# A change to a kernel

A Trainium2 kernel in raw Bass for eight cores. Each change is traced through the code before it is run; then its result is given, and at the end why.

## The inputs

From the reference program:

~~~python
kernel_name = 'mk_decoder_preln_d2_seqx_r4_1bd807'
~~~

The reference program's inputs, by name, type and shape, before any split over the cores:

~~~text
x: float32 [8, 256, 256]
ctx_1024: float32 [8, 77, 256]
mask_1x1xSxS2_fk1: float32 [1, 1, 256, 77]
L0_attn_w_qkv: float32 [768, 256]
L0_attn_b_qkv: float32 [768]
L0_attn_qn_w: float32 [16]
L0_attn_kn_w: float32 [16]
L0_attn_w_proj: float32 [256, 256]
L0_attn_b_proj: float32 [256]
L0_xattn_Wq: float32 [256, 256]
L0_xattn_Wk: float32 [256, 256]
L0_xattn_Wv: float32 [256, 256]
L0_xattn_gq: float32 [16]
L0_xattn_bq: float32 [16]
L0_xattn_gk: float32 [16]
L0_xattn_bk: float32 [16]
L0_xattn_Wo: float32 [256, 256]
L0_xattn_bo: float32 [256]
L0_ffn_centroids: float32 [16, 256]
L0_ffn_expert_biases: float32 [16]
L0_ffn_Wr: float32 [16, 256, 256]
L0_ffn_br: float32 [16, 256]
L0_ffn_Ws: float32 [2, 256, 256]
L0_ffn_bs: float32 [2, 256]
L1_attn_Wq: float32 [256, 256]
L1_attn_bq: float32 [256]
L1_attn_Wk: float32 [256, 256]
L1_attn_bk: float32 [256]
L1_attn_Wv: float32 [256, 256]
L1_attn_bv: float32 [256]
L1_attn_Wo: float32 [256, 256]
L1_attn_bo: float32 [256]
L1_attn_head_mask: float32 [16]
L1_xattn_wq_w: float32 [256, 256]
L1_xattn_wq_b: float32 [256]
L1_xattn_wk_w: float32 [256, 256]
L1_xattn_wk_b: float32 [256]
L1_xattn_wv_w: float32 [256, 256]
L1_xattn_wv_b: float32 [256]
L1_xattn_dense_w: float32 [256, 256]
L1_xattn_dense_b: float32 [256]
L1_ffn_sim_matrix: float32 [256, 8]
L1_ffn_gates: float32 [8]
L1_ffn_q_proj: float32 [8, 256, 128]
L1_ffn_k_proj: float32 [8, 256, 128]
L1_ffn_v_proj: float32 [8, 256, 128]
L1_ffn_o_proj: float32 [8, 128, 256]
~~~

## The kernel

This version passes the check below. Parts that the changes do not touch are left out, as marked.

~~~python
import numpy as np
from contextlib import ExitStack, contextmanager
import concourse.bass as bass
from concourse import mybir
# ... lines 5 to 11 stand in the diff
CORES = 8
S, C = 256, 256
SK = 77
H, DH = 16, 16
P = 128
T = S // P
CT = C // P
PARTS = 6
ROWS = PARTS * DH
HG = 4
G = H // HG
LN_EPS = 1e-5
RMS_EPS = 1e-6
SCALE = DH ** -0.5
N_ROUTED, N_ATTN = 16, 8
TILES_OF = (slice(0, 1), slice(1, 3))
# ... lines 28 to 34 stand in the diff
def wait_apart(engine):
    engine.nop(nofuse=True)
@contextmanager
def layer_block_of(nc, signals):
    with nc.Block() as block:
        yield block
    nc.clear_and_free_semaphores(signals)
    nc.all_engine_barrier()
def tile(t):
    return slice(t * P, (t + 1) * P)
def heads(g):
    return slice(g * HG, (g + 1) * HG)
Q_HIGH, K_HIGH = 0, 2
BOTH_HIGH = 2
BOTH_MIDDLE = 5
Q_MIDDLE, K_MIDDLE = 4, 1
Q_LOW, K_LOW = 3, 0
FIRST_MAXIMA, LEAD = 6, 8
def maxima_after(h):
    return range(max(FIRST_MAXIMA, h + LEAD - 1 if h else 0), min(h + LEAD, H))
def of_both(parts, t, q_block, k_block):
    v = parts[:, t, 0, :, q_block, :]
    return bass.AP(v.tensor, v.offset, [v.ap[0], (H * ROWS + (k_block - q_block) * DH, 2)] + list(v.ap[1:]))
def self_attention(nc, shared, name, wqkv, bqkv, wo, keys, gains=None, opening=None, wait_weights=None, wait_late=None, start_others=None):
    x = shared.x
    q_stack, k_stack = shared.q_stack, shared.k_stack
    with ExitStack() as ctx:
        def sb(n, shape, dt=fp32):
            return ctx.enter_context(nc.sbuf_tensor(f"{name}_{n}", shape, dt))
# ... lines 64 to 66 left out
        def signal(n):
            signals.append(nc.alloc_semaphore(f"{name}_{n}"))
            return signals[-1]
# ... lines 70 to 290 left out
        def _(act):
            def xn_transposed(t):
                act.wait_ge(xn_t_in_psum, t + 1)
                nc.scalar.activation(xn_t[:, :, tile(t)], xn_bank[t], ACT.Copy).then_inc(xn_t_done, 1)
# ... lines 295 to 303 left out
            def high(t):
                act.wait_ge(qk_ready, t + 1)
                for which, block in enumerate((Q_HIGH, K_HIGH)):
                    nc.scalar.activation(parts[:, t, which, :, block:block + 3, :],
                                         qk[:, t, which].rearrange("p (h d) -> p h d", d=DH).unsqueeze(2).broadcast_to([P, H, 3, DH]), ACT.Copy)\
                        .then_inc(high_done, 1)
            def middle_again(t):
                act.wait_ge(middle_done, t + 1)
                nc.scalar.activation(of_both(parts, t, Q_MIDDLE, K_MIDDLE), of_both(parts, t, BOTH_MIDDLE, BOTH_MIDDLE), ACT.Copy)\
                    .then_inc(middle_again_done, 1)
            def copy_k_stack(g):
                act.wait_ge(k_stack_in_psum, g + 1)
                nc.scalar.activation(k_stack[0:ROWS, heads(g), :], stack_view[0][0:ROWS], ACT.Copy).then_inc(k_stack_done, 1)
            def max_transposed(g):
                act.wait_ge(max_t_in_psum, g + 1)
                nc.scalar.activation(q_stack[ROWS:ROWS + 2 * HG, heads(g), :],
                                     max_t_view[g % 2].unsqueeze(1).broadcast_to([2 * HG, HG, S]), ACT.Copy).then_inc(max_t_done, 1)
# ... lines 321 to 358 left out
        def _(dve):
# ... lines 360 to 376 left out
            def split_rest(t):
# ... lines 378 to 380 left out
                nc.vector.tensor_tensor(rest_t, qk[:, t].rearrange(by_head, d=DH), of_both(parts, t, BOTH_HIGH, BOTH_HIGH), ALU.subtract)\
# ... lines 382 to 385 left out
                nc.vector.tensor_tensor(of_both(parts, t, Q_LOW, K_LOW), rest_t, of_both(parts, t, BOTH_MIDDLE, BOTH_MIDDLE), ALU.subtract)\
# ... lines 387 to 399 left out
            def max_parts(g):
# ... lines 401 to 403 left out
                nc.vector.tensor_tensor(neg_max_parts[:, :, g, 1], neg_max[:, :, heads(g)], neg_max_parts[:, :, g, 0], ALU.subtract)\
# ... lines 405 to 423 left out
            for t in range(T):
                nc.vector.tensor_scalar(xn[:, t], x[:, t, :], mean_var[:, t, 0:1], rstd[:, t:t + 1], ALU.subtract, ALU.mult)\
# ... lines 426 to 468 left out
class ContextKeys:
    def __init__(self, nc, shared, name, wkv, bkv=None, gain=None, offset=None, wq=None, wait=None):
        self.wait = wait
# ... lines 472 to 482 left out
    def copy(self, act, bank):
        act.wait_ge(self.in_psum, 1)
        self.nc.scalar.activation(self.shared.ctx_kv[0:SK, :], bank[0:SK, :], ACT.Copy).then_inc(self.copied, 1)
    def prepare(self, pool):
# ... lines 487 to 515 left out
        if self.wq is not None:
# ... lines 517 to 519 left out
            step(ops.tensor_tensor(wq, wq, shared.wq_sums[:, :].unsqueeze(2).broadcast_to([P, CT * H, DH]), ALU.subtract))
# ... lines 521 to 524 left out
        else:
# ... lines 526 to 528 left out
            step(ops.tensor_tensor(k, k, per_head(sums), ALU.subtract))
# ... lines 530 to 538 left out
            for part in range(C_ROWS):
                step(ops.tensor_copy(parts[:, :, ROWS + part], sums))
                if part + 1 < C_ROWS:
                    step(ops.tensor_tensor(sums, sums, parts[:, :, ROWS + part], ALU.subtract))
# ... lines 543 to 546 left out
        step(ops.tensor_tensor(k, k, block(BOTH_HIGH)[:, :, 0], ALU.subtract))
        for middle in (BOTH_MIDDLE, K_MIDDLE):
            step(ops.tensor_copy(block(middle)[:, :, 0], k))
        ops.tensor_tensor(block(K_LOW)[:, :, 0], k, block(BOTH_MIDDLE)[:, :, 0], ALU.subtract).then_inc(self.parts_done, 1)
# ... lines 551 to 560 left out
    def copy_stack(self, act, banks):
        for n in range(2):
            act.wait_ge(self.stack_in_psum, n + 1)
            self.nc.scalar.activation(self.shared.ctx_stack[0:self.rows, n * H // 2:(n + 1) * H // 2, :],
                                      self.stack_view(banks, n)[0:self.rows, :, 0:SK], ACT.Copy).then_inc(self.stack_done, 1)
def cross_attention(nc, shared, name, keys, wq, wo, bq=None, mask=None, at_end=None):
# ... lines 567 to 569 left out
    with ExitStack() as ctx:
        def sb(n, shape, dt=fp32):
            return ctx.enter_context(nc.sbuf_tensor(f"{name}_{n}", shape, dt))
# ... lines 573 to 575 left out
        def signal(n):
            signals.append(nc.alloc_semaphore(f"{name}_{n}"))
            return signals[-1]
# ... lines 579 to 776 left out
        def _(act):
            def xn_transposed(t):
                act.wait_ge(xn_t_in_psum, t + 1)
                nc.scalar.activation(xn_t[:, :, tile(t)], xn_bank[t], ACT.Copy).then_inc(xn_t_done, 1)
# ... lines 781 to 788 left out
            def high(t):
                act.wait_ge(q_done, t + 1)
                nc.scalar.activation(parts[:, t, :, Q_HIGH:Q_HIGH + 3, :], q[:, t].unsqueeze(2).broadcast_to([P, H, 3, DH]), ACT.Copy)\
                    .then_inc(high_done, 1)
            def copy_stack(g):
                act.wait_ge(stack_in_psum, g + 1)
                nc.scalar.activation(q_stack[0:ROWS, heads(g), :], stack_view[g % 2][0:ROWS], ACT.Copy).then_inc(even_stack_done, 1)
# ... lines 796 to 834 left out
        def _(dve):
# ... lines 836 to 845 left out
            def split_rest(t):
                dve.wait_ge(high_done, t + 1)
                nc.vector.tensor_tensor(rest[:, t], q[:, t], parts[:, t, :, Q_HIGH, :], ALU.subtract).then_inc(rest_done, 1)
# ... lines 849 to 852 left out
                nc.vector.tensor_tensor(parts[:, t, :, Q_LOW, :], rest[:, t], parts[:, t, :, Q_MIDDLE, :], ALU.subtract).then_inc(low_done, 1)
# ... lines 854 to 882 left out
            for t in range(T):
                nc.vector.tensor_scalar(xn[:, t], x[:, t, :], mean_var[:, t, 0:1], rstd[:, t:t + 1], ALU.subtract, ALU.mult)\
# ... lines 885 to 912 left out
                    copy_attn(g)
            for t in range(T):
                dve.wait_ge(out_in_psum, t + 1)
                nc.vector.tensor_tensor(x[:, t, :], out_bank[t], x[:, t, :], ALU.add).then_inc(x_done, 1)
            dve.wait_ge(x_done, T)
BANKS = 4
def shared_and_routed_experts(nc, shared, name, centroids, bias, wr, ws, wb):
    x = shared.x
    PAIRS = N_ROUTED // 2
    USES = PAIRS * T
    w_pair = [wr[:, :, 2 * n:2 * n + 2, :].rearrange("p a e c -> p a (e c)") for n in range(PAIRS)]
    with ExitStack() as ctx:
        def sb(n, shape, dt=fp32):
            return ctx.enter_context(nc.sbuf_tensor(f"{name}_{n}", shape, dt))
        def ps(n, shape, dt=fp32):
            return ctx.enter_context(nc.psum_tensor(f"{name}_{n}", shape, dt))
        signals = []
        def signal(n):
            signals.append(nc.alloc_semaphore(f"{name}_{n}"))
            return signals[-1]
        stats = sb("stats", [P, T, 6])
        mean_var = sb("mean_var", [P, T, 2])
        var_eps = sb("var_eps", [P, T])
# ... lines 936 to 945 stand in the diff
        neg_top = sb("neg_top", [P, T])
        exps = sb("exps", [P, T, N_ROUTED])
        total = sb("total", [P, T])
        recip = sb("recip", [P, T])
        softmax = sb("softmax", [P, T, N_ROUTED + 6])
        top = sb("top", [P, T, 8])
        best_two = sb("best_two", [P, T, 8])
        others = sb("others", [P, T, N_ROUTED + 6])
        gates = sb("gates", [P, T, 32])
        gates_t = sb("gates_t", [32, S])
        acc = un
        expert_bank = [ps(f"expert_bank{n}", [P, 2 * C]) for n in range(BANKS)]
        u_t_bank = [expert_bank[BANKS - T + t][:, 0:C].rearrange("p (c s) -> p c s", c=CT) for t in range(T)]
        logits_bank = ps("logits_bank", [P, T, N_ROUTED])
        gates_bank = ps("gates_bank", [32, S])
        shared_bank = ps("shared_bank", [P, T, C])
        constants_done = signal("constants_done")
        stats_done = signal("stats_done")
        moments_done = signal("moments_done")
        var_eps_done = signal("var_eps_done")
        rstd_done = signal("rstd_done")
# ... lines 967 to 976 stand in the diff
        logits_done = signal("logits_done")
        neg_top_done = signal("neg_top_done")
        exps_done = signal("exps_done")
        recip_done = signal("recip_done")
        softmax_done = signal("softmax_done")
        top_done = signal("top_done")
        best_two_done = signal("best_two_done")
        others_done = signal("others_done")
        gates_done = signal("gates_done")
        gates_t_in_psum = signal("gates_t_in_psum")
        gates_t_done = signal("gates_t_done")
        shared_in_psum = signal("shared_in_psum")
        expert_in_psum = signal("expert_in_psum")
        shared_added = signal("shared_added")
        first_added = signal("first_added")
        pair_added = signal("pair_added")
        block = ctx.enter_context(layer_block_of(nc, signals))
        @block.gpsimd
        def _(pool):
            constants = 0
            def constant(place, value):
                nonlocal constants
                constants += 1
                nc.gpsimd.memset(place, value).then_inc(constants_done, 1)
                pool.wait_ge(constants_done, constants)
            def low(pair):
                pool.wait_ge(w_high_done, pair + 1)
                nc.gpsimd.tensor_tensor(w_low[:, pair], w_pair[pair], w_high[:, pair].bitcast(fp32), ALU.subtract).then_inc(w_low_done, 1)
# ... lines 1005 to 1012 left out
            for pair in range(1, PAIRS):
                low(pair)
            pool.wait_ge(w_low_done, PAIRS)
        @block.tensor
        def _(pe):
            def transpose_u(t):
                pe.wait_ge(u_done, t + 1)
                for c in range(CT):
                    last = nc.tensor.transpose(u_t_bank[t][:, c, :], un[:, t, tile(c)], shared.ident[:, :])
                last.then_inc(u_t_in_psum, 1)
            def route():
                pe.wait_ge(u_t_done, T)
                for t in range(T):
                    for c in range(CT):
                        last = nc.tensor.matmul(logits_bank[:, t, :], u_t[:, c, tile(t)], centroids[:, c, :], start=(c == 0), stop=(c == CT - 1))
# ... lines 1028 to 1033 left out
            def shared_experts():
                for t in range(T):
                    for c in range(CT):
                        nc.tensor.matmul(shared_bank[:, t, :], u_t[:, c, tile(t)], ws[:, c, :], start=(t == 0 and c == 0), stop=False)
# ... lines 1038 to 1042 left out
            def experts(n):
                pair, t = n // T, n % T
                if n >= BANKS:
                    pe.wait_ge(pair_added, n - BANKS + 1)
                pe.wait_ge(u_high_done, t + 1)
                pe.wait_ge(w_high_done, pair + 1)
                products = ((u_high, w_high), (u_low, w_high), (u_high, w_low))
                for k, (u_part, w_part) in enumerate(products):
                    if k == 1:
                        pe.wait_ge(u_low_done, t + 1)
                    if k == 2:
                        pe.wait_ge(w_low_done, pair + 1)
                    for c in range(CT):
                        last = nc.tensor.matmul(expert_bank[n % BANKS][:, :], u_part[:, c, tile(t)], w_part[:, pair, c, :],
                                                start=(k == 0 and c == 0), stop=(k == len(products) - 1 and c == CT - 1))
                last.then_inc(expert_in_psum, 1)
            shared.keep_warm(expert_bank[0][:, 0:S], f"{name}_norm")
            for t in range(T):
                transpose_u(t)
            route()
            shared_experts()
            for n in range(USES):
                experts(n)
                if n == 1:
                    transpose_gates()
                if n == 2:
# ... lines 1069 to 1107 stand in the diff
                    .then_inc(logits_done, 1)
                dve.wait_ge(logits_done, 1)
                nc.vector.tensor_reduce(neg_top[:, :], logits[:, :, :], AX.X, ALU.max, negate=True).then_inc(neg_top_done, 1)
            def gate():
                dve.wait_ge(exps_done, T)
                nc.vector.reciprocal(recip[:, :], total[:, :]).then_inc(recip_done, 1)
                dve.wait_ge(recip_done, 1)
                dve.wait_ge(constants_done, 4)
                for t in range(T):
                    nc.vector.tensor_scalar(softmax[:, t, 0:N_ROUTED], exps[:, t, :], recip[:, t:t + 1], None, ALU.mult).then_inc(softmax_done, 1)
                for t in range(T):
                    dve.wait_ge(softmax_done, t + 1)
                    wait_apart(dve)
                    nc.vector.max(top[:, t, :], softmax[:, t, :]).then_inc(top_done, 1)
                dve.wait_ge(top_done, T)
                nc.vector.tensor_copy(best_two[:, :, 0:2], top[:, :, 0:2]).then_inc(best_two_done, 1)
                dve.wait_ge(best_two_done, 1)
                wait_apart(dve)
                for t in range(T):
                    nc.vector.match_replace(others[:, t, :], best_two[:, t, :], softmax[:, t, :], 0.0).then_inc(others_done, 1)
                dve.wait_ge(others_done, T)
                nc.vector.tensor_tensor(gates[:, :, 0:N_ROUTED], softmax[:, :, 0:N_ROUTED], others[:, :, 0:N_ROUTED], ALU.subtract)\
                    .then_inc(gates_done, 1)
            def add_u(t):
                nc.vector.tensor_tensor(acc[:, t, :], x[:, t, :], un[:, t, :], ALU.add).then_inc(shared_added, 1)
            def add_shared(t):
                dve.wait_ge(shared_in_psum, 1)
                dve.wait_ge(shared_added, t + 1)
                nc.vector.tensor_tensor(acc[:, t, :], shared_bank[:, t, :], acc[:, t, :], ALU.add).then_inc(shared_added, 1)
            def add_experts(n):
                e, t = 2 * (n // T), n % T
                dve.wait_ge(expert_in_psum, n + 1)
                for k in range(2):
                    if k == 1:
                        dve.wait_ge(first_added, n + 1)
                    elif n < T:
                        dve.wait_ge(shared_added, T + t + 1)
                    else:
                        dve.wait_ge(pair_added, n - T + 1)
                    dst = x[:, t, :] if n >= USES - T and k == 1 else acc[:, t, :]
                    nc.vector.scalar_tensor_tensor(dst, expert_bank[n % BANKS][:, k * C:(k + 1) * C], gates[:, t, e + k:e + k + 1],
                                                   acc[:, t, :], ALU.mult, ALU.add).then_inc((first_added, pair_added)[k], 1)
            for t in range(T):
                nc.vector.bn_stats(stats[:, t], x[:, t, :]).then_inc(stats_done, 1)
            for t in range(T):
                dve.wait_ge(stats_done, t + 1)
                wait_apart(dve)
# ... lines 1155 to 1168 stand in the diff
            dve.wait_ge(u_t_in_psum, T)
# ... lines 1170 to 1183 stand in the diff
def attention_of_experts(nc, shared, name, sim, gate, wqkv, wo, causal, store, wait_weights):
    x = shared.x
    with ExitStack() as ctx:
        def sb(n, shape, dt=fp32):
            return ctx.enter_context(nc.sbuf_tensor(f"{name}_{n}", shape, dt))
        def ps(n, shape, dt=fp32):
            return ctx.enter_context(nc.psum_tensor(f"{name}_{n}", shape, dt))
        signals = []
        def signal(n):
            signals.append(nc.alloc_semaphore(f"{name}_{n}"))
            return signals[-1]
        stats = sb("stats", [P, T, 6])
        mean_var = sb("mean_var", [P, T, 2])
        var_eps = sb("var_eps", [P, T])
        rstd = sb("rstd", [P, T])
        un = sb("un", [P, T, C])
        un_sq = sb("un_sq", [P, T, C])
        norm_sq = sb("norm_sq", [P, T])
# ... lines 1202 to 1211 stand in the diff
        sim_norm = sb("sim_norm", [P, N_ATTN])
        logits = sb("logits", [P, T, N_ATTN + 6])
        active = sb("active", [P, T, N_ATTN])
        n_active = sb("n_active", [P, T])
        inactive = sb("inactive", [P, T])
        top = sb("top", [P, T, 8])
        best_two = sb("best_two", [P, T, 8])
        others = sb("others", [P, T, N_ATTN + 6])
        fallback = sb("fallback", [P, T, N_ATTN])
        experts = sb("experts", [P, T, N_ATTN])
        gated = sb("gated", [P, T, N_ATTN])
        absent = sb("absent", [P, T, N_ATTN])
        gated_used = sb("gated_used", [P, T, N_ATTN])
        masked_logits = sb("masked_logits", [P, T, N_ATTN])
        neg_top = sb("neg_top", [P, T])
        route_exps = sb("route_exps", [P, T, N_ATTN])
        route_total = sb("route_total", [P, T])
        route_recip = sb("route_recip", [P, T])
        weights = sb("weights", [P, T, N_ATTN])
        out_weights = sb("out_weights", [P, T, N_ATTN])
        qkv = sb("qkv", [P, T, 3, P])
        qk_t = sb("qk_t", [P, 2, S])
        scores = sb("scores", [P, 3, P])
        neg_max = sb("neg_max", [P, T])
# ... lines 1236 to 1241 left out
        ring = [ps(f"ring{n}", [P, 4 * P]) for n in range(RING)]
        qk_t_bank = ps("qk_t_bank", [P, 2, S])
        route_bank = ps("route_bank", [P, 4, P])
        scores_bank = ps("scores_bank", [P, 4, P])
        attn_bank = ps("attn_bank", [P, 2, S])
        logits_bank = route_bank[:, 0, 0:T * N_ATTN].rearrange("p (t e) -> p t e", t=T)
        sim_bank = route_bank[:, 1, 0:N_ATTN]
        u_t_bank = [ring[RING - T + t][:, 0:C].rearrange("p (c s) -> p c s", c=CT) for t in range(T)]
        exps_t_bank = route_bank[:, 0:3, :]
        constants_done = signal("constants_done")
        sim_sq_done = signal("sim_sq_done")
        sim_sq_in_psum = signal("sim_sq_in_psum")
        sim_norm_sq_done = signal("sim_norm_sq_done")
        sim_norm_done = signal("sim_norm_done")
        sim_done = signal("sim_done")
        gate_done = signal("gate_done")
        stats_done = signal("stats_done")
        moments_done = signal("moments_done")
        var_eps_done = signal("var_eps_done")
        rstd_done = signal("rstd_done")
        u_done = signal("u_done")
        sq_done = signal("sq_done")
        norm_eps_done = signal("norm_eps_done")
# ... lines 1265 to 1274 stand in the diff
        logits_done = signal("logits_done")
        active_done = signal("active_done")
        n_active_done = signal("n_active_done")
        inactive_done = signal("inactive_done")
        top_done = signal("top_done")
        best_two_done = signal("best_two_done")
        others_done = signal("others_done")
        fallback_done = signal("fallback_done")
        experts_done = signal("experts_done")
        gated_done = signal("gated_done")
        absent_done = signal("absent_done")
        gated_used_done = signal("gated_used_done")
        masked_logits_done = signal("masked_logits_done")
        neg_top_done = signal("neg_top_done")
        route_exps_done = signal("route_exps_done")
        route_recip_done = signal("route_recip_done")
        weights_done = signal("weights_done")
        ring_filled = signal("ring_filled")
        ring_used = signal("ring_used")
        qk_t_in_psum = signal("qk_t_in_psum")
        qk_t_done = signal("qk_t_done")
        scores_in_psum = signal("scores_in_psum")
        scores_done = signal("scores_done")
# ... lines 1298 to 1306 left out
        PAIRS = N_ATTN // 2
        PROJECTED = T * N_ATTN
        def expert_of(t, i):
            return i if t == 0 else (PLAIN + i) % N_ATTN
        def whole(i):
            return wqkv[:, :, expert_of(1, i), :, :].rearrange("p a n d -> p a (n d)")
        block = ctx.enter_context(layer_block_of(nc, signals))
        @block.sync
        def _(sp):
            for t in range(T):
                sp.wait_ge(ring_used, PROJECTED + PAIRS * (t + 1))
                store(sp, t)
        @block.gpsimd
        def _(pool):
# ... lines 1321 to 1332 left out
            def low(i):
                pool.wait_ge(w_high_done, i + 1)
                nc.gpsimd.tensor_tensor(w_low[:, i], whole(i), w_high[:, i].bitcast(fp32), ALU.subtract).then_inc(w_low_done, 1)
# ... lines 1336 to 1348 left out
        @block.tensor
        def _(pe):
            def sim_norms():
                pe.wait_ge(sim_sq_done, 1)
                for c in range(CT):
                    last = nc.tensor.matmul(sim_bank, shared.ones[:, :], sim_sq[:, c, :], start=(c == 0), stop=(c == CT - 1))
                last.then_inc(sim_sq_in_psum, 1)
            def transpose_u(t):
                pe.wait_ge(u_done, t + 1)
                for c in range(CT):
                    last = nc.tensor.transpose(u_t_bank[t][:, c, :], un[:, t, tile(c)], shared.ident[:, :])
                last.then_inc(u_t_in_psum, 1)
            def route():
                pe.wait_ge(u_t_done, T)
                pe.wait_ge(sim_done, 1)
                for t in range(T):
                    for c in range(CT):
                        last = nc.tensor.matmul(logits_bank[:, t, :], u_t[:, c, tile(t)], sim[:, c, :], start=(c == 0), stop=(c == CT - 1))
                last.then_inc(logits_in_psum, 1)
            def project(t, i):
                use = t * N_ATTN + i
                bank = ring[use % RING][:, 0:3 * P]
                if use >= RING:
                    pe.wait_ge(ring_used, use - RING + 1)
                if t == 0 and i < PLAIN:
                    pe.wait_ge(u_t_done, t + 1)
                    for c in range(CT):
                        last = nc.tensor.matmul(bank, u_t[:, c, tile(t)], wqkv[:, c, expert_of(t, i), :, :].rearrange("p n d -> p (n d)"),
                                                start=(c == 0), stop=(c == CT - 1))
                else:
                    split = i if t == 1 else i - PLAIN
                    pe.wait_ge(u_high_done, t + 1)
                    pe.wait_ge(w_high_done, split + 1)
                    products = ((u_high, w_high), (u_low, w_high), (u_high, w_low))
                    for k, (u_part, w_part) in enumerate(products):
                        if k == 1:
                            pe.wait_ge(u_low_done, t + 1)
                        if k == 2:
                            pe.wait_ge(w_low_done, split + 1)
                        for c in range(CT):
                            last = nc.tensor.matmul(bank, u_part[:, c, tile(t)], w_part[:, split, c, :],
                                                    start=(k == 0 and c == 0), stop=(k == len(products) - 1 and c == CT - 1))
                last.then_inc(ring_filled, 1)
            def transpose_qk(t):
                pe.wait_ge(ring_used, N_ATTN * (t + 1))
                if t == 1:
                    pe.wait_ge(qk_t_done, 1)
                for which in range(2):
                    last = nc.tensor.transpose(qk_t_bank[:, which, tile(t)], qkv[:, t, which, :], shared.ident[:, :])
                last.then_inc(qk_t_in_psum, 1)
            def attend(t):
                pe.wait_ge(qk_t_done, t + 1)
# ... lines 1401 to 1422 left out
            def output(t, pair):
                use = PROJECTED + t * PAIRS + pair
                pe.wait_ge(attn_done, t + 1)
                pe.wait_ge(ring_used, use - RING + 1)
                nc.tensor.matmul(ring[use % RING][:, :], attn_t[:, tile(t)], wo[:, 2 * pair:2 * pair + 2, :].rearrange("p a c -> p (a c)"),
# ... lines 1428 to 1456 left out
            for pair in range(PAIRS):
                output(1, pair)
        @block.scalar
        def _(act):
            def square(t):
                act.wait_ge(u_done, t + 1)
                nc.scalar.activation(un_sq[:, t, :], un[:, t, :], ACT.Square, accum_out=norm_sq[:, t:t + 1]).then_inc(sq_done, 1)
            def copy_u_t(t):
                act.wait_ge(u_t_in_psum, t + 1)
                nc.scalar.activation(u_t[:, :, tile(t)], u_t_bank[t], ACT.Copy).then_inc(u_t_done, 1)
            def exponentials_of_routes():
                act.wait_ge(neg_top_done, 1)
                for t in range(T):
                    nc.scalar.activation(route_exps[:, t, :], masked_logits[:, t, :], ACT.Exp, bias=neg_top[:, t:t + 1],
                                         accum_out=route_total[:, t:t + 1]).then_inc(route_exps_done, 1)
            def copy_qk_t(t):
                act.wait_ge(qk_t_in_psum, t + 1)
                nc.scalar.activation(qk_t[:, :, tile(t)], qk_t_bank[:, :, tile(t)], ACT.Copy).then_inc(qk_t_done, 1)
            def exponentials(t):
                act.wait_ge(max_done, t + 1)
                nc.scalar.activation(exps[:, TILES_OF[t], :], scores[:, TILES_OF[t], :], ACT.Exp, bias=neg_max[:, t:t + 1],
                                     accum_out=total[:, t:t + 1]).then_inc(exps_done, 1)
            def copy_exps_t(t):
                act.wait_ge(exps_t_in_psum, t + 1)
                nc.scalar.activation(exps_t[:, TILES_OF[t], :], exps_t_bank[:, TILES_OF[t], :], ACT.Copy).then_inc(exps_t_done, 1)
# ... lines 1482 to 1505 stand in the diff
                exponentials(t)
                copy_exps_t(t)
                copy_attn(t)
        @block.vector
        def _(dve):
            def gate_sigmoid():
                dve.wait_ge(gate_done, 1)
                nc.vector.tensor_scalar(gate[:, :], gate[:, :], 1.0, None, ALU.add).then_inc(gate_done, 1)
                dve.wait_ge(gate_done, 2)
                nc.vector.reciprocal(gate[:, :], gate[:, :]).then_inc(gate_done, 1)
                dve.wait_ge(gate_done, 3)
            def choose():
                dve.wait_ge(logits_in_psum, 1)
                dve.wait_ge(norm_done, 1)
                for t in range(T):
                    nc.vector.scalar_tensor_tensor(logits[:, t, 0:N_ATTN], logits_bank[:, t, :], norm_recip[:, t:t + 1],
                                                   gate[:, :], ALU.mult, ALU.subtract).then_inc(logits_done, 1)
                dve.wait_ge(logits_done, T)
                dve.wait_ge(constants_done, 2)
                real = logits[:, :, 0:N_ATTN]
                nc.vector.tensor_scalar(active[:, :, :], real, 0.0, None, ALU.is_gt).then_inc(active_done, 1)
                for t in range(T):
                    nc.vector.max(top[:, t, :], logits[:, t, :]).then_inc(top_done, 1)
# ... lines 1529 to 1536 left out
                for t in range(T):
                    nc.vector.match_replace(others[:, t, :], best_two[:, t, :], logits[:, t, :], 4.0).then_inc(others_done, 1)
                dve.wait_ge(others_done, T)
                nc.vector.tensor_tensor(fallback[:, :, :], others[:, :, 0:N_ATTN], real, ALU.not_equal).then_inc(fallback_done, 1)
                dve.wait_ge(fallback_done, 1)
                dve.wait_ge(inactive_done, 1)
                for t in range(T):
                    nc.vector.scalar_tensor_tensor(experts[:, t, :], fallback[:, t, :], inactive[:, t:t + 1], active[:, t, :],
                                                   ALU.mult, ALU.add).then_inc(experts_done, 1)
                dve.wait_ge(experts_done, T)
            def route_logits():
                nc.vector.tensor_scalar(gated[:, :, :], logits[:, :, 0:N_ATTN], 0.0, None, ALU.max).then_inc(gated_done, 1)
                nc.vector.tensor_scalar(absent[:, :, :], experts[:, :, :], 1.0, 1e9, ALU.subtract, ALU.mult).then_inc(absent_done, 1)
                dve.wait_ge(gated_done, 1)
                nc.vector.tensor_tensor(gated_used[:, :, :], gated[:, :, :], experts[:, :, :], ALU.mult).then_inc(gated_used_done, 1)
                dve.wait_ge(absent_done, 1)
                dve.wait_ge(gated_used_done, 1)
                nc.vector.tensor_tensor(masked_logits[:, :, :], absent[:, :, :], gated_used[:, :, :], ALU.add).then_inc(masked_logits_done, 1)
                dve.wait_ge(masked_logits_done, 1)
                nc.vector.tensor_reduce(neg_top[:, :], masked_logits[:, :, :], AX.X, ALU.max, negate=True).then_inc(neg_top_done, 1)
            def route_weights():
                dve.wait_ge(route_exps_done, T)
                nc.vector.reciprocal(route_recip[:, :], route_total[:, :]).then_inc(route_recip_done, 1)
                dve.wait_ge(route_recip_done, 1)
# ... lines 1561 to 1578 stand in the diff
                expert = experts[:, t, expert_of(t, i):expert_of(t, i) + 1]
                total_t = qkv[:, t].rearrange("p a d -> p (a d)")
                if i == 0:
                    nc.vector.tensor_scalar(total_t, ring[use % RING][:, 0:3 * P], expert, None, ALU.mult).then_inc(ring_used, 1)
                else:
                    dve.wait_ge(ring_used, use)
                    nc.vector.scalar_tensor_tensor(total_t, ring[use % RING][:, 0:3 * P], expert, total_t, ALU.mult, ALU.add)\
                        .then_inc(ring_used, 1)
            def maximum(t):
                tiles = TILES_OF[t]
                dve.wait_ge(scores_in_psum, t + 1)
                nc.vector.scalar_tensor_tensor(scores[:, tiles, :], scores_bank[:, tiles, :], P ** -0.5, causal[:, tiles, :], ALU.mult, ALU.add)\
                    .then_inc(scores_done, 1)
                dve.wait_ge(scores_done, t + 1)
                nc.vector.tensor_reduce(neg_max[:, t:t + 1], scores[:, tiles, :], AX.XY, ALU.max, negate=True).then_inc(max_done, 1)
            def weights_of_outputs(t):
                dve.wait_ge(exps_done, t + 1)
                nc.vector.reciprocal(recip[:, t:t + 1], total[:, t:t + 1]).then_inc(recip_done, 1)
                dve.wait_ge(recip_done, t + 1)
                dve.wait_ge(weights_done, T)
                nc.vector.tensor_scalar(out_weights[:, t, :], weights[:, t, :], recip[:, t:t + 1], None, ALU.mult).then_inc(out_weights_done, 1)
                dve.wait_ge(out_weights_done, t + 1)
            def add_output(t, pair):
                use = PROJECTED + t * PAIRS + pair
                bank = ring[use % RING][:, :].rearrange("p (a c) -> p a c", a=2)
                dve.wait_ge(ring_filled, use + 1)
                for k in range(2):
                    if k == 1:
                        dve.wait_ge(first_added, t * PAIRS + pair + 1)
                    elif pair >= 1:
                        dve.wait_ge(ring_used, use)
                    src = x[:, t, :] if pair == 0 and k == 0 else acc[:, t, :]
                    dst = x[:, t, :] if pair == PAIRS - 1 and k == 1 else acc[:, t, :]
                    nc.vector.scalar_tensor_tensor(dst, bank[:, k, :], out_weights[:, t, 2 * pair + k:2 * pair + k + 1], src, ALU.mult, ALU.add)\
                        .then_inc((first_added, ring_used)[k], 1)
            for t in range(T):
                nc.vector.bn_stats(stats[:, t], x[:, t, :]).then_inc(stats_done, 1)
            for t in range(T):
                dve.wait_ge(stats_done, t + 1)
                wait_apart(dve)
                nc.vector.bn_aggr(mean_var[:, t], stats[:, t]).then_inc(moments_done, 1)
            dve.wait_ge(moments_done, T)
            nc.vector.tensor_scalar(var_eps[:, :], mean_var[:, :, 1], LN_EPS, None, ALU.add).then_inc(var_eps_done, 1)
# ... lines 1622 to 1645 stand in the diff
            maximum(0)
            route_weights()
            for i in range(2, N_ATTN):
                add_projected(1, i)
            weights_of_outputs(0)
            add_output(0, 0)
            maximum(1)
            add_output(0, 1)
            add_output(0, 2)
            add_output(0, 3)
            weights_of_outputs(1)
            for pair in range(PAIRS):
                add_output(1, pair)
def decoder(nc, w, out):
    with ExitStack() as ctx:
        def sb(n, shape, dt=fp32):
            return ctx.enter_context(nc.sbuf_tensor(n, shape, dt))
        class Shared:
            pass
        shared = Shared()
        shared.x = sb("x_res", [P, T, C])
        shared.q_stack = sb("q_stack", [P, H, S], bf16)
        shared.k_stack = sb("k_stack", [P, H, S], bf16)
        shared.ident = sb("ident", [P, P])
# ... lines 1670 to 1765 left out
        class Opening:
# ... lines 1767 to 1794 left out
            def scalar(act):
# ... lines 1796 to 1798 left out
                nc.scalar.activation(rows, selection[ROWS:P, :].unsqueeze(1).unsqueeze(3).broadcast_to([P - ROWS, G, HG, S]), ACT.Copy)\
# ... lines 1800 to 1890 left out
~~~

## The check

Each version is built for the chip and then run in the instruction-level simulator with its race detector on. The run must end, and the outputs must be finite and agree with the reference within bounds. A version can fail by a data race, a semaphore race, a deadlock, NaN or inf, wrong values, a read of memory that it has not written, or a refusal by the build. The simulator fills memory that was never written with NaN and refuses most reads of bytes that still belong to an earlier tile.

## Change 1, to the kernel above

~~~diff
--- before.py
+++ after.py
@@ -5,7 +5,6 @@
 fp32 = mybir.dt.float32
 fp32r = mybir.dt.float32r
 bf16 = mybir.dt.bfloat16
-i32 = mybir.dt.int32
 ALU = mybir.AluOpType
 ACT = mybir.ActivationFunctionType
 AX = mybir.AxisListType
@@ -28,7 +27,6 @@
 NORM_EPS = 1e-12
 SK_PAD = 128
 LN_EXP_TABLES = "natural_log_exp_and_others"
-HIGH_BITS = -4096
 LEAST = float(np.finfo(np.float32).min)
 WARM = dict(a0_norm=20, a0_split=40, a0_head=2, x0_norm=14, x0_split=40, f0_norm=16,
             a1_norm=14, a1_split=10, a1_head=2, x1_norm=14, x1_split=19, x1_shift=9, x1_group=6, x1_end=6, f1_norm=20)
@@ -936,10 +934,8 @@
         rstd = sb("rstd", [P, T])
         un = sb("un", [P, T, C])
         u_t = sb("u_t", [P, CT, S])
-        u_bits = sb("u_bits", [P, CT, S])
         u_high = sb("u_high", [P, CT, S], fp32r)
         u_low = sb("u_low", [P, CT, S], fp32r)
-        w_bits = sb("w_bits", [P, 2, CT, 2 * C])
         w_high = sb("w_high", [P, PAIRS, CT, 2 * C], fp32r)
         w_low = sb("w_low", [P, PAIRS, CT, 2 * C], fp32r)
         logits = sb("logits", [P, T, N_ROUTED])
@@ -967,10 +963,8 @@
         u_done = signal("u_done")
         u_t_in_psum = signal("u_t_in_psum")
         u_t_done = signal("u_t_done")
-        u_bits_done = signal("u_bits_done")
         u_high_done = signal("u_high_done")
         u_low_done = signal("u_low_done")
-        w_bits_done = signal("w_bits_done")
         w_high_done = signal("w_high_done")
         w_low_done = signal("w_low_done")
         logits_in_psum = signal("logits_in_psum")
@@ -1069,39 +1063,30 @@
                     biases()
         @block.scalar
         def _(act):
-            def copy_w_high(pair):
-                act.wait_ge(w_bits_done, pair + 1)
-                nc.scalar.activation(w_high[:, pair], w_bits[:, pair % 2], ACT.Copy).then_inc(w_high_done, 1)
-            copy_w_high(0)
+            def round_w_high(pair):
+                nc.scalar.activation(w_high[:, pair], w_pair[pair], ACT.Copy).then_inc(w_high_done, 1)
+            round_w_high(0)
+            round_w_high(1)
             for t in range(T):
                 act.wait_ge(u_t_in_psum, t + 1)
                 nc.scalar.activation(u_t[:, :, tile(t)], u_t_bank[t], ACT.Copy).then_inc(u_t_done, 1)
             for t in range(T):
-                act.wait_ge(u_bits_done, t + 1)
-                nc.scalar.activation(u_high[:, :, tile(t)], u_bits[:, :, tile(t)], ACT.Copy).then_inc(u_high_done, 1)
-            copy_w_high(1)
+                nc.scalar.activation(u_high[:, :, tile(t)], u_t_bank[t], ACT.Copy).then_inc(u_high_done, 1)
+            round_w_high(2)
             act.wait_ge(neg_top_done, 1)
             for t in range(T):
                 nc.scalar.activation(exps[:, t, :], logits[:, t, :], ACT.Exp, bias=neg_top[:, t:t + 1], accum_out=total[:, t:t + 1])\
                     .then_inc(exps_done, 1)
             act.wait_ge(gates_t_in_psum, 1)
             nc.scalar.activation(gates_t[:, :], gates_bank[:, :], ACT.Copy).then_inc(gates_t_done, 1)
-            for pair in range(2, PAIRS):
-                copy_w_high(pair)
+            for pair in range(3, PAIRS):
+                round_w_high(pair)
         @block.vector
         def _(dve):
-            def take_w_high(pair):
-                if pair >= 2:
-                    dve.wait_ge(w_high_done, pair - 1)
-                nc.vector.tensor_scalar(w_bits[:, pair % 2].bitcast(i32), w_pair[pair].bitcast(i32), HIGH_BITS, None, ALU.bitwise_and)\
-                    .then_inc(w_bits_done, 1)
-            def split_u(t):
-                dve.wait_ge(u_t_done, t + 1)
-                nc.vector.tensor_scalar(u_bits[:, :, tile(t)].bitcast(i32), u_t[:, :, tile(t)].bitcast(i32), HIGH_BITS, None, ALU.bitwise_and)\
-                    .then_inc(u_bits_done, 1)
             def take_u_low(t):
-                dve.wait_ge(u_bits_done, t + 1)
-                nc.vector.tensor_tensor(u_low[:, :, tile(t)], u_t[:, :, tile(t)], u_bits[:, :, tile(t)], ALU.subtract).then_inc(u_low_done, 1)
+                dve.wait_ge(u_high_done, t + 1)
+                nc.vector.tensor_tensor(u_low[:, :, tile(t)], u_t[:, :, tile(t)], u_high[:, :, tile(t)].bitcast(fp32), ALU.subtract)\
+                    .then_inc(u_low_done, 1)
             def route():
                 dve.wait_ge(logits_in_psum, 1)
                 nc.vector.tensor_tensor(logits[:, :, :], logits_bank[:, :, :], bias[:, :].unsqueeze(1).broadcast_to([P, T, N_ROUTED]), ALU.add)\
@@ -1155,14 +1140,10 @@
                 nc.vector.bn_aggr(mean_var[:, t], stats[:, t]).then_inc(moments_done, 1)
             dve.wait_ge(moments_done, T)
             nc.vector.tensor_scalar(var_eps[:, :], mean_var[:, :, 1], LN_EPS, None, ALU.add).then_inc(var_eps_done, 1)
-            take_w_high(0)
             dve.wait_ge(rstd_done, 1)
             for t in range(T):
                 nc.vector.tensor_scalar(un[:, t], x[:, t, :], mean_var[:, t, 0:1], rstd[:, t:t + 1], ALU.subtract, ALU.mult)\
                     .then_inc(u_done, 1)
-            take_w_high(1)
-            for t in range(T):
-                split_u(t)
             for t in range(T):
                 take_u_low(t)
             route()
@@ -1170,14 +1151,10 @@
             for t in range(T):
                 add_u(t)
             gate()
-            take_w_high(2)
-            take_w_high(3)
             for t in range(T):
                 add_shared(t)
             for n in range(USES):
                 add_experts(n)
-                if n % T == T - 1 and 4 + n // T < PAIRS:
-                    take_w_high(4 + n // T)
             dve.wait_ge(pair_added, USES)
 RING = 4
 PLAIN = 4
@@ -1202,10 +1179,8 @@
         norm_sq_eps = sb("norm_sq_eps", [P, T])
         norm_recip = sb("norm_recip", [P, T])
         u_t = sb("u_t", [P, CT, S])
-        u_bits = sb("u_bits", [P, CT, S])
         u_high = sb("u_high", [P, CT, S], fp32r)
         u_low = sb("u_low", [P, CT, S], fp32r)
-        w_bits = sb("w_bits", [P, 2, CT, 3 * P])
         w_high = sb("w_high", [P, N_ATTN, CT, 3 * P], fp32r)
         w_low = sb("w_low", [P, N_ATTN, CT, 3 * P], fp32r)
         sim_sq = sb("sim_sq", [P, CT, N_ATTN])
@@ -1265,10 +1240,8 @@
         norm_done = signal("norm_done")
         u_t_in_psum = signal("u_t_in_psum")
         u_t_done = signal("u_t_done")
-        u_bits_done = signal("u_bits_done")
         u_high_done = signal("u_high_done")
         u_low_done = signal("u_low_done")
-        w_bits_done = signal("w_bits_done")
         w_high_done = signal("w_high_done")
         w_low_done = signal("w_low_done")
         logits_in_psum = signal("logits_in_psum")
@@ -1482,24 +1455,23 @@
             def copy_attn(t):
                 act.wait_ge(attn_in_psum, t + 1)
                 nc.scalar.activation(attn_t[:, tile(t)], attn_bank[:, 0, tile(t)], ACT.Copy).then_inc(attn_done, 1)
-            def copy_w_high(i):
-                act.wait_ge(w_bits_done, i + 1)
-                nc.scalar.activation(w_high[:, i], w_bits[:, i % 2], ACT.Copy).then_inc(w_high_done, 1)
-            def copy_u_high(t):
-                act.wait_ge(u_bits_done, t + 1)
-                nc.scalar.activation(u_high[:, :, tile(t)], u_bits[:, :, tile(t)], ACT.Copy).then_inc(u_high_done, 1)
+            def round_w_high(i):
+                nc.scalar.activation(w_high[:, i], whole(i), ACT.Copy).then_inc(w_high_done, 1)
+            def round_u_high(t):
+                nc.scalar.activation(u_high[:, :, tile(t)], u_t_bank[t], ACT.Copy).then_inc(u_high_done, 1)
             nc.scalar.activation(sim_sq[:, :, :], sim[:, :, :], ACT.Square).then_inc(sim_sq_done, 1)
             nc.scalar.activation(gate[:, :], gate[:, :], ACT.Exp, scale=-1.0).then_inc(gate_done, 1)
-            copy_w_high(0)
+            wait_weights(act)
+            round_w_high(0)
+            round_w_high(1)
             copy_u_t(0)
             copy_u_t(1)
+            for t in range(T):
+                round_u_high(t)
             square(0)
             square(1)
-            copy_w_high(1)
-            for t in range(T):
-                copy_u_high(t)
             for i in range(2, N_ATTN):
-                copy_w_high(i)
+                round_w_high(i)
             exponentials_of_routes()
             for t in range(T):
                 copy_qk_t(t)
@@ -1561,18 +1533,10 @@
                 for t in range(T):
                     nc.vector.scalar_tensor_tensor(weights[:, t, :], route_exps[:, t, :], route_recip[:, t:t + 1], experts[:, t, :],
                                                    ALU.mult, ALU.mult).then_inc(weights_done, 1)
-            def take_w_high(i):
-                if i >= 2:
-                    dve.wait_ge(w_high_done, i - 1)
-                nc.vector.tensor_scalar(w_bits[:, i % 2].bitcast(i32), whole(i).bitcast(i32), HIGH_BITS, None, ALU.bitwise_and)\
-                    .then_inc(w_bits_done, 1)
-            def take_u_high(t):
-                dve.wait_ge(u_t_done, t + 1)
-                nc.vector.tensor_scalar(u_bits[:, :, tile(t)].bitcast(i32), u_t[:, :, tile(t)].bitcast(i32), HIGH_BITS, None, ALU.bitwise_and)\
-                    .then_inc(u_bits_done, 1)
             def take_u_low(t):
-                dve.wait_ge(u_bits_done, t + 1)
-                nc.vector.tensor_tensor(u_low[:, :, tile(t)], u_t[:, :, tile(t)], u_bits[:, :, tile(t)], ALU.subtract).then_inc(u_low_done, 1)
+                dve.wait_ge(u_high_done, t + 1)
+                nc.vector.tensor_tensor(u_low[:, :, tile(t)], u_t[:, :, tile(t)], u_high[:, :, tile(t)].bitcast(fp32), ALU.subtract)\
+                    .then_inc(u_low_done, 1)
             def add_projected(t, i):
                 use = t * N_ATTN + i
                 dve.wait_ge(ring_filled, use + 1)
@@ -1622,24 +1586,15 @@
             dve.wait_ge(sim_sq_in_psum, 1)
             nc.vector.tensor_scalar(sim_norm[:, :], sim_bank, NORM_EPS ** 2, None, ALU.max).then_inc(sim_norm_sq_done, 1)
             gate_sigmoid()
-            wait_weights(dve)
-            take_w_high(0)
             dve.wait_ge(rstd_done, 1)
             for t in range(T):
                 nc.vector.tensor_scalar(un[:, t], x[:, t, :], mean_var[:, t, 0:1], rstd[:, t:t + 1], ALU.subtract, ALU.mult)\
                     .then_inc(u_done, 1)
-            take_w_high(1)
-            for t in range(T):
-                take_u_high(t)
             for t in range(T):
                 take_u_low(t)
             choose()
-            take_w_high(2)
-            take_w_high(3)
             for i in range(N_ATTN):
                 add_projected(0, i)
-                if 4 + i < N_ATTN:
-                    take_w_high(4 + i)
             route_logits()
             add_projected(1, 0)
             add_projected(1, 1)
~~~

### Trace

1. The diff, hunk by hunk.
- `i32` and `HIGH_BITS` go.
- Experts layer: `u_bits`, `w_bits` and their two semaphores go.
- Experts, ACT: `copy_w_high` becomes `round_w_high(pair)`, reading `w_pair[pair]` with no wait. `u_high` is now copied from `u_t_bank[t]` (PSUM) rather than from `u_bits`.
- Experts, DVE: `take_w_high` and `split_u` go. `take_u_low` waits on `u_high_done` and subtracts `u_high.bitcast(fp32)`.
- Expert attention: the same buffers and semaphores go.
- Expert attention, ACT: `round_w_high(i)` reads `whole(i)`; `round_u_high(t)` reads `u_t_bank[t]`; `wait_weights(act)` appears.
- Expert attention, DVE: `wait_weights(dve)` and all `take_*_high` calls go; `take_u_low` changes as above.

2. Do the removed names have remaining users? The uses of `w_bits`, `u_bits`, their semaphores, `i32` and `HIGH_BITS` that are printed all lie in removed lines. The back-pressure `dve.wait_ge(w_high_done, pair - 1)` protected the two slots of `w_bits`. Those slots are gone, and `w_high` has one slot per pair, so nothing is left to protect.

3. Are the new operands legal? `nc.scalar.activation(w_high[:, pair], w_pair[pair], ACT.Copy)` reads SBUF `[P, 2, 512]` fp32 and writes the same shape as fp32r. The u form reads PSUM `[P, 2, 128]`, just as the line above it does for `u_t`. ScalarE may read PSUM. `take_u_low` has two SBUF inputs, both starting at partition 0. `u_high.bitcast(fp32)` mirrors the Pool line `w_high[:, pair].bitcast(fp32)`.

4. Does the arithmetic still hold? Formerly the high part had its low 12 bits cleared and was then copied to fp32r. Now the copy to fp32r does the rounding itself. The Trainium skill, on DMA, says that a float32r destination always casts; it does not say how ScalarE rounds one. If the write rounds, `u_t - u_high` yields the remainder and the three products keep their precision. If it stored unrounded bits, the low part would be zero and precision would fall. This remains a small value risk.

5. Experts: are the weights present when ACT reads them at the start of the block? The old DVE read `w_pair[0]` after only `stats_done` and `moments_done`, both raised by DVE itself in this block, so no wait in this block covered `wr`. The load must have been awaited earlier, and `layer_block_of` ends each such block with `nc.all_engine_barrier()`, which orders ACT as well as DVE. The earlier load wait itself is in lines left out.

6. Experts: who may overwrite `u_t_bank` during the new reads? `expert_bank[BANKS - T + t]` with BANKS = 4 and T = 2 gives bank 2 for t = 0 and bank 3 for t = 1. PE, after `shared_experts()`, runs `experts(n)`:
- n = 0: bank 0, waits `u_high_done >= 1`.
- n = 1: bank 1, waits `u_high_done >= 2`.
- n = 2: bank 2, t = 0; the wait of 2 has already passed on this queue, so both PSUM reads are complete.
- n = 3: bank 3, covered the same way.
- n = 15: bank 3, waits `pair_added >= 12`.
`route()` and `shared_experts()` use `logits_bank` and `shared_bank`. No overlap here: `pe.wait_ge(u_high_done, t + 1)` closes it.

7. Experts, DVE: `take_u_low(t)` reads `u_t`, but the `u_t_done` wait left with `split_u`. ACT issues u_t(0), u_t(1), u_high(0), u_high(1), so `u_high_done` comes from a later ACT instruction. The Trainium skill calls the ScalarE queue strict FIFO but does not state outright that an increment covers every earlier ACT write. The two writes are at least one instruction earlier, and t = 0 has u_t(1) in between. It is a lesser doubt, not a settled fault. `u_low` is consumed behind `u_low_done`.

8. Experts: can it deadlock? ACT gives w_high 0, 1, 2, then waits `neg_top_done`, which needs `route()` on PE and DVE and, ahead of it on DVE, `take_u_low`, whose `u_high_done` ACT has given before this wait. `gates_t_in_psum` needs experts 0 and 1, that is pair 0 and `gates_done`. Pairs 3 to 7 follow. Pool's `low` trails `w_high_done`. PE waits for pair 3 at n = 6, after the gates transpose. No cycle.

9. Expert attention: weights. `wait_weights(act)` precedes `round_w_high(0)`. PE's plain projections read `wqkv` directly, and wait on `u_t_done`, which ACT raises only in `copy_u_t`, after `wait_weights(act)`. Pool's `low` waits on `w_high_done`. These readers are ordered behind the load.

10. Expert attention: who may overwrite `u_t_bank` here? `ring[RING - T + t]` with RING = 4 gives ring[2] for t = 0 and ring[3] for t = 1. ACT now runs `copy_u_t(0)`, `copy_u_t(1)`, then `round_u_high(0)` reading ring[2] and `round_u_high(1)` reading ring[3]. PE's `project(0, i)` by hand:
- i = 0: use 0, ring[0]; `use >= RING` is false; `t == 0 and i < PLAIN` (4) is true, so the only wait is `u_t_done >= 1`.
- i = 1: ring[1], the same wait.
- i = 2: use 2, ring[2], again only `u_t_done >= 1`.
- i = 3: use 3, ring[3], the same.
- i = 4: use 4, waits `ring_used >= 1` and `u_high_done >= 1`, writing ring[0].
So the `u_high_done` wait arrives two uses too late.

11. Does something else order uses 2 and 3 behind the new reads? `route()` waits `u_t_done >= 2` and `sim_done`. That count of 2 is met when `copy_u_t(1)` completes, before either `round_u_high` does. `sim_done` comes from the similarity norms, not from `u_high`. `ring_used` is not waited on for uses 0 to 3. Formerly these two waits sufficed, because `copy_u_t` was the last reader of ring[2] and ring[3] and `u_high` came from SBUF. PE's top-level call order lies in left-out lines 1428 to 1456; the printed helpers hold no wait that covers this.

12. Consequence. The matmul `project(0, 2)` writes `ring[2][:, 0:384]` with `start=True`, while `u_t_bank[0]` occupies columns 0 to 255 of that bank. This is a TensorE write against a ScalarE read of the same bytes and bank, unordered. The Trainium skill's PSUM page says the hardware neither arbitrates nor stalls such a pair and that the reader may get wrong data. If the write landed first, `u_high` would hold projections, giving wrong values too, but the unordered access is the fault met first.

13. The remaining places. `square` after `round_u_high` reads only `un`. `take_u_low` has the doubt of step 7. `choose()` waits `logits_in_psum`, and `add_projected(0, i)` waits `ring_filled`; removing `take_w_high` between them adds no cycle.

14. Weighing. The experts layer is guarded, since its every expert product waits on `u_high_done`. The expert attention is not: its first four projections wait on `u_t_done` alone, and two of them land in the banks that `round_u_high` still reads. No printed wait on any schedule orders that pair. The rounding doubt and the `u_t` doubt are only possible. The forecast is a data race on ring[2], then on ring[3].

Verdict before the run: it fails with a data race (chance of passing: 7 in 100).

### Result

The version failed with a data race.

~~~text
PsumBankConflict: PSUM bank conflict (core 0): PE WRITE(f1_ring2) and the earlier Activation READ(f1_ring2) both use PSUM bank 2, partitions 0-31, and nothing orders them: the earlier instruction is Activation instruction #149 and engine PE is only synchronized with Activation instructions through #148.
Prior Instruction I-2959 : ACT Activation out=[dt.float32r@f1_u_high_set:[[512, 128], [256, 2], [1, 128]]] in=[dt.float32@f1_ring2_set:[[512, 128], [1, 256]], 0, 1, 0] func=ActivationFunctionType.Copy  update:S[f1_u_high_done]++1
Current Instruction I-2762 :  PE Matmult wait:S[f1_u_t_done]>=1 out=[dt.float32@f1_ring2_set:[[512, 128], [1, 384]]] in=[dt.float32@experts_set+768:[[8704, 128], [1, 384]], dt.float32@f1_u_t_set:[[512, 128], [1, 128]]] start_tensor_calc=True stop_tensor_calc=False tile_size=(128, 128) tile_position=(0, 0) 
~~~

## Trying a fix

Steps 10 to 12 found it: Activation #149, `round_u_high(0)`, reads `f1_ring2`, while PE's `project(0, 2)` waits for `f1_u_t_done` alone and is ordered through #148. Uses 2 and 3 must wait for `u_high_done` 1 and 2; a wait there keeps the new PSUM source.

~~~diff
--- before.py
+++ after.py
@@ -1346,4 +1346,6 @@
                 if t == 0 and i < PLAIN:
                     pe.wait_ge(u_t_done, t + 1)
+                    if use >= RING - T:
+                        pe.wait_ge(u_high_done, use - (RING - T) + 1)
                     for c in range(CT):
                         last = nc.tensor.matmul(bank, u_t[:, c, tile(t)], wqkv[:, c, expert_of(t, i), :, :].rearrange("p n d -> p (n d)"),
~~~

Use 2 now waits for the read of ring[2], use 3 for that of ring[3]. ACT gives both counts after waits on `u_t_in_psum` only, before anything that needs a projection, so no cycle appears. The same `take_u_low` ordering got through the experts layer. The rounding of `u_high` and `w_high` to fp32r stays a value risk that the race may have hidden, but a modest one. Chance of passing: 88 in 100.

The patched version passed the check.

The run confirms that the added waits close the reported pair; they were not tried apart, and the patched version was not run on a chip. The patch cures the fault and keeps the PSUM source. The forecast's "after waits on `u_t_in_psum` only" is false: `wait_weights(act)` also stands before those reads, though it needs no projection.

## Why change 1 failed

The deciding rule is in the message and in the PSUM page of the Trainium skill: a TensorE write and a ScalarE read must not meet in one bank and quadrant. By that page an overlap on a chip raises `PSUM_COLLISION` and spoils data. Before the change `copy_u_t` was ACT's last printed reader of those banks, so the `u_t_done` waits protected them: that of use 2 for a count of 1 covers `ring[2]`, and that of `route()` for a count of 2 covers `ring[3]`.

The trace in hindsight. Steps 10 to 12 decided it, and the pair they name is the very one in the message. The message says nothing of the `ring[3]` pair.

Step 10's "two uses too late" holds for `ring[2]`. For `ring[3]`, written at use 3, the step stops short: the wait at use 4 asks only for a count of 1, and by use number a count of 2 is first waited for at use 8, where t = 1.

The call order of step 11 rested on left-out lines. The message bears it out: #148, just before `round_u_high(0)`, is `copy_u_t(1)`, so PE had already waited for a `u_t_done` count of 2, which only `route()` asks for ahead of use 2. The doubts of steps 4 and 7, rounding to fp32r and the `u_t` read behind `u_high_done`, stay as they were in the patched version, so the simulator accepts both; that settles nothing about the chip.

To carry over. When a change adds a second engine read of a PSUM bank that is later reused, check that each next writer of that bank and quadrant is ordered behind the new read, by a wait on its increment or by a wait that already covers it, as an earlier one on the writer's queue does in step 6. Include the first uses of a ring, where the usual reuse wait is skipped.
